# A change to a kernel

A Trainium2 kernel in raw Bass. Each change is traced through the code before it is run; then its result is given, and at the end why.

## The reference

~~~python
import numpy as np
import jax
import jax.numpy as jnp
def _softmax(x, axis=-1):
    return jax.nn.softmax(x, axis=axis)
def _gelu(x):
    return jax.nn.gelu(x, approximate=True)
def _silu(x):
    return jax.nn.silu(x)
def _sigmoid(x):
    return jax.nn.sigmoid(x)
def _layernorm(x, axis=-1, eps=1e-05):
    m = jnp.mean(x, axis=axis, keepdims=True)
    v = jnp.var(x, axis=axis, keepdims=True)
    return (x - m) / jnp.sqrt(v + eps)
def _scatter_add(tgt, idx, src, axis=0):
    return tgt.at[idx].add(src)
def _segment_sum(src, seg, n):
    return jax.ops.segment_sum(src, seg, n)
kernel_name = 'mk_adj_preln_d1_adj_r2_279961'
def setup_inputs(seed: int=0):
    np.random.seed(seed)
    _w = jnp.asarray
    def _rec_inputs():
        import jax
        import jax.numpy as jnp
        _gk = jax.random.key(seed)
        x = -9.806e-05 + 1 * jax.random.normal(jax.random.fold_in(_gk, 1), (8192, 64), jnp.float32)
        _w = (1.0 + jnp.arange(8192, dtype=jnp.float32)) ** (-0.5)
        _w = _w / _w.mean()
        _pij = jnp.clip(0.000244141 * _w[:, None] * _w[None, :], 0.0, 1.0)
        _a = jax.random.uniform(jax.random.fold_in(_gk, 2), (8192, 8192)) < _pij
        adj = _a.astype(jnp.int32)
        return (x, adj)
    x, adj = _rec_inputs()
    def _L0_gnn_setup():
        import jax, jax.numpy as jnp
        import numpy as np
        ALPHA = 0.2
        MASK_VAL = -9000000000000000.0
        key = jax.random.key(seed)
        k1, k2, k3 = jax.random.split(key, 3)
        N, D = (4096, 64)
        h = jax.random.normal(k1, (N, D), dtype=jnp.float32)
        adj = jax.random.randint(k2, (N, N), 0, 2, dtype=jnp.int32)
        a = jax.random.normal(k3, (2 * D, 1), dtype=jnp.float32) * (1.414 / np.sqrt(D))
        return {'h': h, 'adj': adj, 'a': a}
    _L0_gnn_all = _L0_gnn_setup()
    _L0_gnn_in = {k: v for k, v in _L0_gnn_all.items() if k in ('a',)}
    del _L0_gnn_all
    return {'x': x, 'adj': adj, 'L0_gnn_a': _L0_gnn_in['a']}
def reference(x, adj, L0_gnn_a):
    import jax
    import jax.numpy as jnp
    def _L0_gnn_ref(h, adj, a):
        import jax, jax.numpy as jnp
        import numpy as np
        ALPHA = 0.2
        MASK_VAL = -9000000000000000.0
        D = h.shape[1]
        wh1 = h @ a[:D, :]
        wh2 = h @ a[D:, :]
        e = wh1 + wh2.T
        e = jnp.where(e > 0, e, ALPHA * e)
        scores = jnp.where(adj > 0, e, MASK_VAL)
        attention = jax.nn.softmax(scores, axis=1)
        h_prime = attention @ h
        return jax.nn.relu(h_prime)
    h = jnp.maximum(_layernorm(x, axis=-1), 0.0)
    x = x + _L0_gnn_ref(h, adj, L0_gnn_a)
    return x
_drawn_inputs = setup_inputs
def setup_inputs(seed=0):
    import zlib
    import numpy as np
    out = dict(_drawn_inputs(seed))
    spreads = {}
    factors = {}
    for name, (base, spread) in spreads.items():
        noise = np.random.default_rng([zlib.crc32(name.encode()), seed]).standard_normal(out[name].shape)
        drawn = base * np.exp(spread * noise) if base else spread * noise
        out[name] = jnp.asarray(drawn.astype(out[name].dtype))
    for name, factor in factors.items():
        out[name] = (out[name] * factor).astype(out[name].dtype)
    return out
~~~

## The kernel

This version passes the check below. Parts that the changes do not touch are left out, as marked.

~~~python
from contextlib import ExitStack
import concourse.bass as bass
from concourse import mybir
ALU = mybir.AluOpType
ACT = mybir.ActivationFunctionType
AX = mybir.AxisListType
F32 = mybir.dt.float32
BF16 = mybir.dt.bfloat16
F16 = mybir.dt.float16
I16 = mybir.dt.int16
I32 = mybir.dt.int32
RMAX = bass.bass_isa.ReduceOp.max
P = 128
LEAK = 0.2
EPS = 1e-5
BIG = 2.0 ** 64
LOW = 2.0 ** 11
SCALE = 2.0 ** 12
TILES = 4
ROWS = TILES * P
QUAD = 4
QCOLS = QUAD * P
SPAN = 10.0
SLOTS = 8
TURN_RING = 2
SIDE_RING = 4
SPLIT_RING = 4
GROUPS = 4
PART = 16
def gat_layer(nc, x, adj, a, out):
    N, D = x.shape
    NC = N // P
    NB = N // ROWS
    W = D + 1
    BODY = SLOTS * QUAD
    ITERS = NC // BODY
    GC = NC // GROUPS
    GCOLS = GC * P
    assert ITERS * BODY == NC and GCOLS == 2048 and ITERS == 2
    x_cols = x.rearrange("(c p) d -> p c d", p=P)
    out_rows = out.rearrange("(b t p) d -> p b t d", p=P, t=TILES)
    x_rows = x.rearrange("(b t p) d -> p b t d", p=P, t=TILES)
    adj_rows = adj.rearrange("(b t p) j -> p b t j", p=P, t=TILES)
    a_row = a.rearrange("k o -> o k")
    a_cols = a.rearrange("(k d) o -> d (k o)", k=2)
    with ExitStack() as ctx:
        def sb(name, shape, dt=F32):
            return ctx.enter_context(nc.sbuf_tensor(name, [P] + shape, dt))
        def sem(name):
            return ctx.enter_context(nc.semaphore(name))
        turned = ctx.enter_context(nc.psum_tensor("turned", [P, TURN_RING, QUAD * ROWS], BF16))
        acc = ctx.enter_context(nc.psum_tensor("acc", [P, TILES, 512], F32))
        halves = [turned[:].rearrange("p r n -> p (r n)").bitcast(F32), acc[:].rearrange("p t n -> p (t n)")]
        h = sb("h", [NC, D])
        x_block = sb("x_block", [TILES, D])
        ident = sb("ident", [P])
        ident_b = sb("ident_b", [P], BF16)
        s_row = sb("s_row", [N])
# ... lines 59 to 61 left out
        val1 = sb("val1", [NC, 2 * W], F16)
        val2 = sb("val2", [NC, 2 * W], F16)
        coef = sb("coef", [NC, 4])
        h_sum = sb("h_sum", [D])
        zero_w = sb("zero_w", [P], BF16)
        zero_v = sb("zero_v", [4 * W], BF16)
        edges = sb("edges", [SLOTS, TILES, QCOLS], BF16)
        side = sb("side", [SIDE_RING, QUAD * ROWS], BF16)
        split = sb("split", [SPLIT_RING, 2, QUAD * ROWS], BF16)
# ... lines 71 to 77 left out
        inv = sb("inv", [TILES])
        att = sb("att", [TILES, D])
        y = sb("y", [TILES, D])
        big = sb("big", [2, PART, W])
        prod = side[:].rearrange("p r n -> p (r n)").bitcast(F32).rearrange("p (c d) -> p c d", d=D)
        h_t = split[:].rearrange("p r k n -> p (r k n)").bitcast(F32)
        a_b = sb("a_b", [2 * D])
        a_c = sb("a_c", [2])
        a_rep = sb("a_rep", [P])
        ones = sb("ones", [P])
        mean = sb("mean", [NC])
        var = sb("var", [NC])
        std = sb("std", [NC])
        quo = sb("quo", [NC])
        rstd = sb("rstd", [NC])
        s = sb("s", [NC])
        hs_part = sb("hs_part", [GROUPS])
        hs_col = sb("hs_col", [1])
        hs_diag = sb("hs_diag", [D])
        ext = sb("ext", [2])
        top = sb("top", [2])
        wide = sb("wide", [1])
        wide_i = sb("wide_i", [1], I32)
        neg_t = sb("neg_t", [NC])
        eb = sb("eb", [2])
        bexp = sb("bexp", [NC])
        dexp = sb("dexp", [NC])
        xs, xm, x1, x2 = mean, var, std, quo
        e1 = sb("e1", [NC])
        e2 = sb("e2", [NC])
        x_in = [sem(f"x_in{i}") for i in range(2)]
        a_in = sem("a_in")
        ident_zero = sem("ident_zero")
        ident_set = sem("ident_set")
        consts_set = sem("consts_set")
        a_rep_set = sem("a_rep_set")
        centred = sem("centred")
        squared = sem("squared")
        var_ready = sem("var_ready")
        std_ready = sem("std_ready")
        h_ready = sem("h_ready")
        h_turned = sem("h_turned")
        h_t_ready = sem("h_t_ready")
        s_spread = sem("s_spread")
        s_row_ready = sem("s_row_ready")
        t_big_ready = sem("t_big_ready")
        ext_ready = sem("ext_ready")
        top_ready = sem("top_ready")
        wide_ready = sem("wide_ready")
        exp_bias = sem("exp_bias")
        exp_ready = sem("exp_ready")
        big_ready = sem("big_ready")
        near_ready = sem("near_ready")
        values_ready = sem("values_ready")
        diag_ready = sem("diag_ready")
        s_cols = sem("s_cols")
        s_ready = sem("s_ready")
        row_args = sem("row_args")
        row_exp = sem("row_exp")
        coef_ready = sem("coef_ready")
# ... lines 138 to 154 left out
        half = [slice(0, NC // 2), slice(NC // 2, NC)]
        part = [slice(i, i + PART) for i in range(0, NC, PART)]
# ... lines 157 to 165 left out
        def attend(eng, b, first=False):
# ... lines 167 to 174 left out
                eng.wait_ge(y_done, b)
            eng.tensor_tensor(att[:], filled[:], inv[:].unsqueeze(2).to_broadcast([P, TILES, D]),
                              ALU.mult).then_inc(att_done, 1)
        def flat(ap):
            return ap.rearrange("p a b c -> p (a b c)").bitcast(F32)
        room = flat(split[:])
        run, marked, m_row, score = (room[:, i * ROWS:(i + 1) * ROWS] for i in range(4))
# ... lines 182 to 185 left out
        g_edges = edges[:, SLOTS - 1]
        g_turned = turned[:, 0, 0:ROWS]
        QUADS = NC // QUAD
# ... lines 189 to 220 left out
        def general_act(act):
            with act.Fori(0, NB * NC) as n:
                act.wait_ge(g_score, 4 * n + 4)
                act.activation(weight, score, ACT.Exp).then_inc(g_exp, 1)
        def general_pe(pe):
            pe.sem_inc(g_turn, QUAD)
            pe.sem_inc(g_used, 1)
            def turn_chunk(b, half_pass, u, c):
                pe.wait_ge(g_read, ((b * 2 + half_pass) * QUADS + u) * QUAD + c + 1)
                for k in range(TILES):
                    ins = pe.transpose(g_turned[:, k * P:(k + 1) * P], g_edges[:, k, c * P:(c + 1) * P], ident_b[:])
                ins.then_inc(g_turn, 1)
            with pe.Fori(0, NB) as b:
                with pe.Fori(0, QUADS) as u:
# ... lines 235 to 335 left out
        @block.sync
        def _(sp):
            for i in range(2):
                sp.dma_start(h[:, half[i]], x_cols[:, half[i]]).then_inc(x_in[i], 16)
            sp.dma_start(a_b[:], a_row.to_broadcast([P, 2 * D])).then_inc(a_in, 16)
            with nc.allow_non_contiguous_dma(reason="128 numbers"):
                sp.dma_start(a_c[0:D, :], a_cols).then_inc(a_in, 16)
            sp.wait_ge(wide_ready, 1)
            with sp.If(sp.value_load(wide_i[0:1, 0:1], min_val=0, max_val=1) == 0):
                sp.dma_start(x_block[:], x_rows[:, 0]).then_inc(x_block_in, 16)
                with sp.Fori(0, NB - 1) as b:
                    sp.wait_ge(y_done, b + 1)
                    sp.dma_start(out_rows[:, b], y[:]).then_inc(y_out, 16)
                    sp.dma_start(x_block[:], x_rows[:, b + 1]).then_inc(x_block_in, 16)
                sp.wait_ge(y_done, NB)
                sp.dma_start(out_rows[:, NB - 1], y[:]).then_inc(y_out, 16)
                sp.wait_ge(y_out, 16 * NB)
            with sp.Else():
                general_sp(sp)
        @block.gpsimd
        def _(pool):
            def load(b, it, slot):
                col = it * (BODY * P) + slot * QCOLS
                pool.dma_start(edges[:, slot], adj_rows[:, b, :, bass.ds(col, QCOLS)]).then_inc(slot_in[slot], 16)
            def loads(b, it):
                for slot in range(SLOTS):
                    pool.wait_ge(turn_done, (b * ITERS + it - 1) * SLOTS + slot + 1)
                    load(b, it, slot)
            pool.memset(ident[:], 0.0).then_inc(ident_zero, 1)
            pool.memset(ident_b[:], 0.0).then_inc(ident_zero, 1)
            pool.wait_ge(ident_zero, 2)
            for eye in (ident, ident_b):
                pool.affine_select(out=eye[:], in_=eye[:], compare_op=ALU.not_equal, fill=1.0, base=0,
                                   pattern=[[-1, P]], channel_multiplier=1).then_inc(ident_set, 1)
            for slot in range(SLOTS):
                load(0, 0, slot)
            pool.wait_ge(ext_ready, 2)
            pool.partition_all_reduce(top[:], ext[:], P, RMAX).then_inc(top_ready, 1)
            pool.wait_ge(wide_ready, 1)
            with pool.If(pool.value_load(wide_i[0:1, 0:1], min_val=0, max_val=1) == 0):
                loads(0, 1)
                pool.wait_ge(coef_ready, 4)
                pool.wait_ge(s_ready, 2)
                loads(1, 0)
                combine(pool, 0)
                loads(1, 1)
                attend(pool, 0, first=True)
                with pool.Fori(2, NB) as b:
                    loads(b, 0)
                    combine(pool, b - 1)
                    loads(b, 1)
                    attend(pool, b - 1)
            with pool.Else():
                general_pool(pool)
        @block.scalar
        def _(act):
            for i in range(2):
                act.wait_ge(centred, i + 1)
                act.activation(prod[:, half[i]], h[:, half[i]], ACT.Square).then_inc(squared, 1)
            act.wait_ge(var_ready, 1)
            act.activation(std[:], var[:], ACT.Sqrt).then_inc(std_ready, 1)
            for g in range(GROUPS):
                act.wait_ge(h_turned, g + 1)
                act.activation(h_t[0:D, g * GCOLS:(g + 1) * GCOLS], halves[g % 2][0:D, :], ACT.Copy,
                               accum_out=hs_part[0:D, g:g + 1]).then_inc(h_t_ready, 1)
            def take_s_row(g):
                act.wait_ge(s_spread, g + 1)
                act.activation(s_row[:, g * GCOLS:(g + 1) * GCOLS], halves[g % 2], ACT.Copy).then_inc(s_row_ready, 1)
            def nearest(i):
                for k, val in ((0, val1), (1, val2)):
                    act.wait_ge(big_ready, 2 * i + k + 1)
                    act.activation(val[:, part[i], 0:W], big[:, k], ACT.Copy, scale=1.0 / LOW).then_inc(near_ready, 1)
            take_s_row(0)
            act.wait_ge(exp_bias, 2)
            act.activation(bexp[:], t[:], ACT.Exp, bias=eb[:, 0:1], scale=1.0).then_inc(exp_ready, 1)
            act.activation(dexp[:], t[:], ACT.Exp, bias=eb[:, 1:2], scale=LEAK).then_inc(exp_ready, 1)
            take_s_row(1)
            nearest(0)
            nearest(1)
            take_s_row(2)
            take_s_row(3)
            act.wait_ge(wide_ready, 1)
            with act.If(act.value_load(wide_i[0:1, 0:1], min_val=0, max_val=1) == 0):
                act.sem_inc(drained, TILES)
                act.wait_ge(t_big_ready, 1)
                act.wait_ge(s_row_ready, GROUPS)
                def take_block(b, k):
                    act.activation(s_block[:, k], s_row[:, bass.ds(b * ROWS, ROWS)], ACT.Copy).then_inc(block_ready, 1)
                def body(b, k, it, first=False, drain_at=None, ahead=True):
                    if it == 0:
                        act.wait_ge(block_ready, b + 1)
                    for g in range(SLOTS):
                        if it == 1 and g == SLOTS // 2 and ahead:
                            take_block(b + 1, 1 - k)
                        q, r = (b * ITERS + it) * SLOTS + g, g % SIDE_RING
                        if not first or g >= SIDE_RING:
                            act.wait_ge(split_done, q - SIDE_RING + 1)
                        for c in range(QUAD):
                            chunk = it * BODY + g * QUAD + c
                            ins = act.activation(side[:, r, c * ROWS:(c + 1) * ROWS], s_block[:, k],
                                                 ACT.Relu, bias=t_big[:, chunk:chunk + 1], scale=BIG)
                        ins.then_inc(side_done, 1)
                        if g == drain_at:
                            drain(b - 1)
                def drain(b):
                    for k in range(TILES):
                        if k < TILES - 1:
                            act.wait_ge(tile_done, b * (TILES - 1) + k + 1)
                        else:
                            act.wait_ge(used, (b + 1) * ITERS * SLOTS)
                        act.activation(sums[:, k], acc[:, k, 0:4 * W].rearrange("p (k w) -> p k w", w=W),
                                       ACT.Copy).then_inc(drained, 1)
                take_block(0, 0)
                body(0, 0, 0, first=True)
                nearest(2)
                nearest(3)
                act.wait_ge(row_args, 2)
                act.activation(e1[:], x1[:], ACT.Exp).then_inc(row_exp, 1)
                act.activation(e2[:], x2[:], ACT.Exp).then_inc(row_exp, 1)
                body(0, 0, 1)
                body(1, 1, 0, drain_at=DRAIN_AT)
                body(1, 1, 1)
                def rows(b, k, ahead=True):
                    act.wait_ge(att_done, b - 1)
                    body(b, k, 0, drain_at=DRAIN_AT)
                    body(b, k, 1, ahead=ahead)
# ... lines 462 to 466 left out
                act.wait_ge(att_done, NB - 1)
                drain(NB - 1)
            with act.Else():
                general_act(act)
        @block.tensor
        def _(pe):
            pe.wait_ge(ident_set, 2)
            for g in range(GROUPS):
                pe.wait_ge(h_ready, g // 2 + 1)
                if g >= 2:
                    pe.wait_ge(h_t_ready, g - 1)
                for c in range(GC):
                    ins = pe.transpose(halves[g % 2][0:D, c * P:(c + 1) * P], h[:, g * GC + c, :], ident[:])
                ins.then_inc(h_turned, 1)
            pe.wait_ge(a_rep_set, 1)
            for g in range(GROUPS):
                pe.wait_ge(h_t_ready, max(g + 1, min(GROUPS, g + 3)))
                if g >= 2:
                    pe.wait_ge(s_row_ready, g - 1)
                for n in range(GCOLS // 512):
                    ins = pe.matmul(halves[g % 2][:, n * 512:(n + 1) * 512], a_rep[0:D, :],
                                    h_t[0:D, g * GCOLS + n * 512:g * GCOLS + (n + 1) * 512], start=True, stop=True)
                ins.then_inc(s_spread, 1)
            def turn(b, it, g):
                pe.wait_ge(slot_in[g], (b * ITERS + it + 1) * 16)
                for c in range(QUAD):
                    for k in range(TILES):
                        o = c * ROWS + k * P
                        ins = pe.transpose(turned[:, g % TURN_RING, o:o + P], edges[:, g, k, c * P:(c + 1) * P],
                                           ident_b[:])
                ins.then_inc(turn_done, 1)
            def add(b, it, g, last_quad):
                pe.wait_ge(split_done, (b * ITERS + it) * SLOTS + g + 1)
                for k in range(TILES):
                    for c in range(QUAD):
                        chunk, o = it * BODY + g * QUAD + c, c * ROWS + k * P
                        for m, val in ((0, val1), (1, val2)):
                            ins = pe.matmul(acc[:, k, m * 2 * W:(m + 1) * 2 * W], split[:, g % SPLIT_RING, m, o:o + P],
                                            val[:, chunk, :], start=False, stop=last_quad and c == QUAD - 1,
                                            skip_group_check=True)
                    if last_quad and k < TILES - 1:
                        ins.then_inc(tile_done, 1)
                ins.then_inc(used, 1)
            def body(b, it, ahead):
                for g in range(SLOTS):
                    n = g + TURN_RING
                    if n < SLOTS or ahead:
                        pe.wait_ge(split_done, (b * ITERS + it) * SLOTS + g + 1)
                        if n < SLOTS:
                            turn(b, it, n)
                        else:
                            turn(*ahead, n - SLOTS)
                    if it == 0 and g == 0:
                        for k in range(TILES):
                            pe.wait_ge(drained, b * TILES + k + 1)
                            pe.matmul(acc[:, k, 0:4 * W], zero_w[:], zero_v[:], start=True, stop=False,
                                      skip_group_check=True)
                    add(b, it, g, it == ITERS - 1 and g == SLOTS - 1)
            pe.wait_ge(s_row_ready, 3)
            for g in range(TURN_RING):
                turn(0, 0, g)
            pe.wait_ge(s_row_ready, 4)
            for c in range(NC):
                pe.matmul(acc[:, 0, c:c + 1], h_t[0:D, c * P:(c + 1) * P], a_c[0:D, 0:1], start=True, stop=True)
            pe.wait_ge(diag_ready, 1)
            pe.matmul(acc[:, 1, 0:D], ones[0:D, :], hs_diag[0:D, :], start=True, stop=True).then_inc(s_cols, 1)
            pe.wait_ge(wide_ready, 1)
            with pe.If(pe.value_load(wide_i[0:1, 0:1], min_val=0, max_val=1) == 0):
                pe.wait_ge(consts_set, 3)
                pe.wait_ge(s_ready, 2)
                pe.wait_ge(values_ready, 4)
                body(0, 0, (0, 1))
                pe.wait_ge(values_ready, 8)
# ... lines 540 to 548 left out
        def _(v):
            steps = [0]
            def link(ins):
                steps[0] += 1
                ins.then_inc(dve_seq, 1)
                v.wait_ge(dve_seq, steps[0])
            def per_chunk(ap, n):
                return ap.unsqueeze(2).to_broadcast([P, ap.shape[1], n])
# ... lines 557 to 566 left out
                v.wait_ge(squared, i + 1)
                link(v.tensor_reduce(var[:, half[i]], prod[:, half[i]], AX.X, ALU.add))
            v.tensor_scalar(var[:], var[:], 1.0 / D, EPS, ALU.mult, ALU.add).then_inc(var_ready, 1)
            v.wait_ge(consts_set, 3)
            v.wait_ge(a_in, 32)
            v.tensor_scalar(a_rep[0:D, :], ones[0:D, :], a_c[0:D, 0:1], None, ALU.mult).then_inc(a_rep_set, 1)
            v.wait_ge(std_ready, 1)
            link(v.reciprocal(quo[:], std[:]))
            link(v.tensor_tensor(quo[:], quo[:], var[:], ALU.mult))
# ... lines 576 to 579 left out
            for i in range(2):
                v.scalar_tensor_tensor(out=h[:, half[i]], in0=h[:, half[i]], scalar=0.0,
                                       in1=per_chunk(rstd[:, half[i]], D), op0=ALU.max, op1=ALU.mult).then_inc(h_ready, 1)
            v.wait_ge(h_ready, 2)
            link(v.tensor_tensor(prod[:], h[:], a_b[:, D:2 * D].unsqueeze(1).to_broadcast([P, NC, D]), ALU.mult))
            link(v.tensor_reduce(t[:], prod[:], AX.X, ALU.add))
            v.tensor_reduce(ext[:, 0:1], t[:], AX.X, ALU.max).then_inc(ext_ready, 1)
            link(v.tensor_scalar(neg_t[:], t[:], -1.0, None, ALU.mult))
            v.tensor_reduce(ext[:, 1:2], neg_t[:], AX.X, ALU.max).then_inc(ext_ready, 1)
            v.tensor_scalar(t_big[:], t[:], BIG, None, ALU.mult).then_inc(t_big_ready, 1)
            v.wait_ge(h_t_ready, GROUPS)
            link(v.tensor_reduce(hs_col[0:D, :], hs_part[0:D, :], AX.X, ALU.add))
            v.wait_ge(ident_set, 2)
            v.tensor_scalar(hs_diag[0:D, :], ident[0:D, 0:D], hs_col[0:D, 0:1], None, ALU.mult).then_inc(diag_ready, 1)
            v.wait_ge(top_ready, 1)
            v.tensor_scalar(eb[:, 0:1], top[:, 0:1], -1.0, None, ALU.mult).then_inc(exp_bias, 1)
            v.tensor_scalar(eb[:, 1:2], top[:, 0:1], -LEAK, None, ALU.mult).then_inc(exp_bias, 1)
            link(v.tensor_tensor(wide[:], top[:, 0:1], top[:, 1:2], ALU.add))
            v.tensor_scalar(wide_i[:], wide[:], SPAN, None, ALU.is_gt).then_inc(wide_ready, 1)
            v.wait_ge(exp_ready, 2)
            v.tensor_scalar(bexp[:], bexp[:], SCALE * LOW, None, ALU.mult)
            link(v.tensor_scalar(dexp[:], dexp[:], SCALE * LOW, None, ALU.mult))
            def values(i):
                for k, e in ((0, bexp), (1, dexp)):
                    if i:
                        v.wait_ge(values_ready, 2 * i - 1 + k)
                    v.tensor_copy(big[:, k, :, D], e[:, part[i]])
                    v.tensor_tensor(big[:, k, :, 0:D], h[:, part[i]], per_chunk(e[:, part[i]], D),
                                    ALU.mult).then_inc(big_ready, 1)
                for k, val in ((0, val1), (1, val2)):
                    v.wait_ge(near_ready, 2 * i + k + 1)
                    v.scalar_tensor_tensor(out=val[:, part[i], W:2 * W], in0=val[:, part[i], 0:W], scalar=-LOW,
                                           in1=big[:, k], op0=ALU.mult, op1=ALU.add).then_inc(values_ready, 1)
            values(0)
            values(1)
            def body(b, it, first=False, invert_at=None, finish_at=None, early=False):
                for g in range(SLOTS):
                    q, r = (b * ITERS + it) * SLOTS + g, g % SPLIT_RING
                    edge = turned[:, g % TURN_RING].bitcast(F16)
                    v.wait_ge(turn_done, q + 1)
                    v.wait_ge(side_done, q + 1)
                    if not first or g >= SPLIT_RING:
                        v.wait_ge(used, q - SPLIT_RING + 1)
                    v.tensor_tensor(split[:, r, 1], edge, side[:, g % SIDE_RING], ALU.is_gt).then_inc(neg_done, 1)
                    v.wait_ge(neg_done, q + 1)
                    v.tensor_tensor(split[:, r, 0], edge, split[:, r, 1].bitcast(I16), ALU.is_gt).then_inc(split_done, 1)
                    if g == invert_at:
                        invert(b - 1)
                    if g == finish_at:
                        if not early:
                            v.wait_ge(y_out, 16 * (b - 1))
                        finish(b - 1)
# ... lines 632 to 639 left out
            def finish(b):
                v.wait_ge(att_done, b + 1)
                v.wait_ge(x_block_in, 16 * (b + 1))
                v.scalar_tensor_tensor(out=y[:], in0=att[:], scalar=0.0, in1=x_block[:],
                                       op0=ALU.max, op1=ALU.add).then_inc(y_done, 1)
            v.wait_ge(s_cols, 1)
            v.tensor_copy(s[:], acc[:, 0, 0:NC]).then_inc(s_ready, 1)
            v.tensor_copy(h_sum[:], acc[:, 1, 0:D]).then_inc(s_ready, 1)
            v.wait_ge(wide_ready, 1)
            with v.If(v.value_load(wide_i[0:1, 0:1], min_val=0, max_val=1) == 0):
                body(0, 0, first=True)
                values(2)
                values(3)
                v.wait_ge(s_ready, 2)
                link(v.tensor_scalar(xs[:], s[:], top[:, 0:1], None, ALU.add))
                link(v.scalar_tensor_tensor(out=xm[:], in0=xs[:], scalar=LEAK, in1=xs[:], op0=ALU.mult, op1=ALU.max))
                v.tensor_tensor(x1[:], xs[:], xm[:], ALU.subtract).then_inc(row_args, 1)
                v.scalar_tensor_tensor(out=x2[:], in0=xs[:], scalar=LEAK, in1=xm[:], op0=ALU.mult,
                                       op1=ALU.subtract).then_inc(row_args, 1)
                v.wait_ge(row_exp, 2)
                for k, e in ((0, e1), (2, e2)):
                    v.tensor_copy(coef[:, :, k], e[:]).then_inc(coef_ready, 1)
                    v.tensor_scalar(coef[:, :, k + 1], e[:], 1.0 / LOW, None, ALU.mult).then_inc(coef_ready, 1)
                body(0, 1)
                body(1, 0)
                body(1, 1, invert_at=1, finish_at=3, early=True)
                with v.Fori(2, NB) as b:
# ... lines 667 to 673 left out
            with v.Else():
                general_v(v)
    return nc
DRAIN_AT = 1
def kernel(**inputs):
    import numpy as _np
    import concourse.bacc as _bacc
    from concourse import mybir as _mybir
    from concourse.bass_utils import run_bass_kernel_spmd as _run
    nc = _bacc.Bacc("TRN2", target_bir_lowering=False, num_devices=1)
    arrays, args = {}, []
    for name in ("x", "adj", "L0_gnn_a"):
        v = _np.ascontiguousarray(inputs[name])
        arrays[f"in_{name}"] = v
        args.append(nc.dram_tensor(f"in_{name}", v.shape, _mybir.dt.from_np(v.dtype), kind="ExternalInput").ap())
    out = nc.dram_tensor("out", inputs["x"].shape, _mybir.dt.float32, kind="ExternalOutput").ap()
    gat_layer(nc, *args, out)
    r = _run(nc, [arrays], core_ids=[0])
    return r.results[0]["out"]
~~~

## The check

Each version is built for the chip and then run in the instruction-level simulator with its race detector on. The run must end, and the outputs must be finite and agree with the reference within bounds. A version can fail by a data race, a semaphore race, a deadlock, NaN or inf, wrong values, a read of memory that it has not written, or a refusal by the build. The simulator fills memory that was never written with NaN and refuses most reads of bytes that still belong to an earlier tile.

## Change 1, to the kernel above

~~~diff
--- before.py
+++ after.py
@@ -22,11 +22,13 @@
 QCOLS = QUAD * P
 SPAN = 10.0
 SLOTS = 8
+DRAIN_AT = 1
 TURN_RING = 2
 SIDE_RING = 4
 SPLIT_RING = 4
-GROUPS = 4
+GROUPS = 8
 PART = 16
+ROW_EARLY = 3
 def gat_layer(nc, x, adj, a, out):
     N, D = x.shape
     NC = N // P
@@ -36,13 +38,13 @@
     ITERS = NC // BODY
     GC = NC // GROUPS
     GCOLS = GC * P
-    assert ITERS * BODY == NC and GCOLS == 2048 and ITERS == 2
-    x_cols = x.rearrange("(c p) d -> p c d", p=P)
-    out_rows = out.rearrange("(b t p) d -> p b t d", p=P, t=TILES)
-    x_rows = x.rearrange("(b t p) d -> p b t d", p=P, t=TILES)
-    adj_rows = adj.rearrange("(b t p) j -> p b t j", p=P, t=TILES)
+    HC = 512 // D
+    assert ITERS * BODY == NC and GCOLS == 1024 and ITERS == 2 and TILES == QUAD
+    x_cols = x.rearrange("(q p c) d -> p q c d", p=P, c=QUAD)
+    out_rows = out.rearrange("(b p t) d -> p b t d", p=P, t=TILES)
+    x_rows = x.rearrange("(b p t) d -> p b t d", p=P, t=TILES)
+    adj_rows = adj.rearrange("(b p t) j -> p b t j", p=P, t=TILES)
     a_row = a.rearrange("k o -> o k")
-    a_cols = a.rearrange("(k d) o -> d (k o)", k=2)
     with ExitStack() as ctx:
         def sb(name, shape, dt=F32):
             return ctx.enter_context(nc.sbuf_tensor(name, [P] + shape, dt))
@@ -50,7 +52,7 @@
             return ctx.enter_context(nc.semaphore(name))
         turned = ctx.enter_context(nc.psum_tensor("turned", [P, TURN_RING, QUAD * ROWS], BF16))
         acc = ctx.enter_context(nc.psum_tensor("acc", [P, TILES, 512], F32))
-        halves = [turned[:].rearrange("p r n -> p (r n)").bitcast(F32), acc[:].rearrange("p t n -> p (t n)")]
+        row_psum = acc[:].rearrange("p t n -> p (t n)")
         h = sb("h", [NC, D])
         x_block = sb("x_block", [TILES, D])
         ident = sb("ident", [P])
@@ -78,12 +80,11 @@
         inv = sb("inv", [TILES])
         att = sb("att", [TILES, D])
         y = sb("y", [TILES, D])
-        big = sb("big", [2, PART, W])
+        big = sb("big", [2, 2, PART, W])
         prod = side[:].rearrange("p r n -> p (r n)").bitcast(F32).rearrange("p (c d) -> p c d", d=D)
-        h_t = split[:].rearrange("p r k n -> p (r k n)").bitcast(F32)
+        prod_t = split[:].rearrange("p r k n -> p (r k n)").bitcast(F32)[:, 0:NC * D].rearrange("p (c d) -> p c d", d=D)
         a_b = sb("a_b", [2 * D])
-        a_c = sb("a_c", [2])
-        a_rep = sb("a_rep", [P])
+        s_t = sb("s_t", [P])
         ones = sb("ones", [P])
         mean = sb("mean", [NC])
         var = sb("var", [NC])
@@ -91,9 +92,6 @@
         quo = sb("quo", [NC])
         rstd = sb("rstd", [NC])
         s = sb("s", [NC])
-        hs_part = sb("hs_part", [GROUPS])
-        hs_col = sb("hs_col", [1])
-        hs_diag = sb("hs_diag", [D])
         ext = sb("ext", [2])
         top = sb("top", [2])
         wide = sb("wide", [1])
@@ -110,14 +108,17 @@
         ident_zero = sem("ident_zero")
         ident_set = sem("ident_set")
         consts_set = sem("consts_set")
-        a_rep_set = sem("a_rep_set")
         centred = sem("centred")
         squared = sem("squared")
         var_ready = sem("var_ready")
         std_ready = sem("std_ready")
         h_ready = sem("h_ready")
-        h_turned = sem("h_turned")
-        h_t_ready = sem("h_t_ready")
+        prod_t_ready = sem("prod_t_ready")
+        h_added = sem("h_added")
+        h_sum_ready = sem("h_sum_ready")
+        s_ready = sem("s_ready")
+        s_turned = sem("s_turned")
+        s_t_ready = sem("s_t_ready")
         s_spread = sem("s_spread")
         s_row_ready = sem("s_row_ready")
         t_big_ready = sem("t_big_ready")
@@ -126,12 +127,10 @@
         wide_ready = sem("wide_ready")
         exp_bias = sem("exp_bias")
         exp_ready = sem("exp_ready")
+        exp_scaled = sem("exp_scaled")
         big_ready = sem("big_ready")
         near_ready = sem("near_ready")
         values_ready = sem("values_ready")
-        diag_ready = sem("diag_ready")
-        s_cols = sem("s_cols")
-        s_ready = sem("s_ready")
         row_args = sem("row_args")
         row_exp = sem("row_exp")
         coef_ready = sem("coef_ready")
@@ -175,6 +174,14 @@
                 eng.wait_ge(y_done, b)
             eng.tensor_tensor(att[:], filled[:], inv[:].unsqueeze(2).to_broadcast([P, TILES, D]),
                               ALU.mult).then_inc(att_done, 1)
+        def make_big(eng, i):
+            for k, e in ((0, bexp), (1, dexp)):
+                if i >= 2:
+                    eng.wait_ge(values_ready, 2 * (i - 2) + k + 1)
+                eng.tensor_copy(big[:, i % 2, k, :, D], e[:, part[i]])
+                eng.tensor_tensor(big[:, i % 2, k, :, 0:D], h[:, part[i]],
+                                  e[:, part[i]].unsqueeze(2).to_broadcast([P, PART, D]),
+                                  ALU.mult).then_inc(big_ready, 1)
         def flat(ap):
             return ap.rearrange("p a b c -> p (a b c)").bitcast(F32)
         room = flat(split[:])
@@ -228,7 +235,7 @@
             def turn_chunk(b, half_pass, u, c):
                 pe.wait_ge(g_read, ((b * 2 + half_pass) * QUADS + u) * QUAD + c + 1)
                 for k in range(TILES):
-                    ins = pe.transpose(g_turned[:, k * P:(k + 1) * P], g_edges[:, k, c * P:(c + 1) * P], ident_b[:])
+                    ins = pe.transpose(g_turned[:, k * P:(k + 1) * P], g_edges[:, k, c::QUAD], ident_b[:])
                 ins.then_inc(g_turn, 1)
             with pe.Fori(0, NB) as b:
                 with pe.Fori(0, QUADS) as u:
@@ -336,10 +343,10 @@
         @block.sync
         def _(sp):
             for i in range(2):
-                sp.dma_start(h[:, half[i]], x_cols[:, half[i]]).then_inc(x_in[i], 16)
+                quads = slice(i * NC // QUAD // 2, (i + 1) * NC // QUAD // 2)
+                sp.dma_start(h[:, half[i]].rearrange("p (q c) d -> p q c d", c=QUAD),
+                             x_cols[:, quads]).then_inc(x_in[i], 16)
             sp.dma_start(a_b[:], a_row.to_broadcast([P, 2 * D])).then_inc(a_in, 16)
-            with nc.allow_non_contiguous_dma(reason="128 numbers"):
-                sp.dma_start(a_c[0:D, :], a_cols).then_inc(a_in, 16)
             sp.wait_ge(wide_ready, 1)
             with sp.If(sp.value_load(wide_i[0:1, 0:1], min_val=0, max_val=1) == 0):
                 sp.dma_start(x_block[:], x_rows[:, 0]).then_inc(x_block_in, 16)
@@ -357,8 +364,8 @@
             def load(b, it, slot):
                 col = it * (BODY * P) + slot * QCOLS
                 pool.dma_start(edges[:, slot], adj_rows[:, b, :, bass.ds(col, QCOLS)]).then_inc(slot_in[slot], 16)
-            def loads(b, it):
-                for slot in range(SLOTS):
+            def loads(b, it, slots=range(SLOTS)):
+                for slot in slots:
                     pool.wait_ge(turn_done, (b * ITERS + it - 1) * SLOTS + slot + 1)
                     load(b, it, slot)
             pool.memset(ident[:], 0.0).then_inc(ident_zero, 1)
@@ -369,13 +376,28 @@
                                    pattern=[[-1, P]], channel_multiplier=1).then_inc(ident_set, 1)
             for slot in range(SLOTS):
                 load(0, 0, slot)
+            pool.wait_ge(a_in, 16)
+            for i in range(2):
+                pool.wait_ge(h_ready, i + 1)
+                pool.tensor_tensor(prod_t[:, half[i]], h[:, half[i]],
+                                   a_b[:, D:2 * D].unsqueeze(1).to_broadcast([P, NC // 2, D]),
+                                   ALU.mult).then_inc(prod_t_ready, 1)
             pool.wait_ge(ext_ready, 2)
             pool.partition_all_reduce(top[:], ext[:], P, RMAX).then_inc(top_ready, 1)
+            pool.wait_ge(exp_scaled, 2)
+            make_big(pool, 1)
             pool.wait_ge(wide_ready, 1)
             with pool.If(pool.value_load(wide_i[0:1, 0:1], min_val=0, max_val=1) == 0):
-                loads(0, 1)
+                for i in (2, 3):
+                    make_big(pool, i)
+                    for k, val in ((0, val1), (1, val2)):
+                        pool.wait_ge(big_ready, 2 * i + k + 1)
+                        pool.tensor_scalar(val[:, part[i], 0:W], big[:, i % 2, k], 1.0 / LOW, None,
+                                           ALU.mult).then_inc(near_ready, 1)
+                    loads(0, 1, range(2 * (i - 2), 2 * (i - 1)))
+                loads(0, 1, range(4, SLOTS))
                 pool.wait_ge(coef_ready, 4)
-                pool.wait_ge(s_ready, 2)
+                pool.wait_ge(h_sum_ready, 1)
                 loads(1, 0)
                 combine(pool, 0)
                 loads(1, 1)
@@ -394,34 +416,32 @@
                 act.activation(prod[:, half[i]], h[:, half[i]], ACT.Square).then_inc(squared, 1)
             act.wait_ge(var_ready, 1)
             act.activation(std[:], var[:], ACT.Sqrt).then_inc(std_ready, 1)
-            for g in range(GROUPS):
-                act.wait_ge(h_turned, g + 1)
-                act.activation(h_t[0:D, g * GCOLS:(g + 1) * GCOLS], halves[g % 2][0:D, :], ACT.Copy,
-                               accum_out=hs_part[0:D, g:g + 1]).then_inc(h_t_ready, 1)
             def take_s_row(g):
                 act.wait_ge(s_spread, g + 1)
-                act.activation(s_row[:, g * GCOLS:(g + 1) * GCOLS], halves[g % 2], ACT.Copy).then_inc(s_row_ready, 1)
+                act.activation(s_row[:, g * GCOLS:(g + 1) * GCOLS], row_psum[:, g % 2 * GCOLS:(g % 2 + 1) * GCOLS],
+                               ACT.Copy).then_inc(s_row_ready, 1)
             def nearest(i):
                 for k, val in ((0, val1), (1, val2)):
                     act.wait_ge(big_ready, 2 * i + k + 1)
-                    act.activation(val[:, part[i], 0:W], big[:, k], ACT.Copy, scale=1.0 / LOW).then_inc(near_ready, 1)
-            take_s_row(0)
+                    act.activation(val[:, part[i], 0:W], big[:, i % 2, k], ACT.Copy,
+                                   scale=1.0 / LOW).then_inc(near_ready, 1)
+            act.wait_ge(s_turned, 1)
+            act.activation(s_t[0:NC, :], acc[0:NC, TILES - 1, 0:P], ACT.Copy).then_inc(s_t_ready, 1)
+            for g in range(ROW_EARLY):
+                take_s_row(g)
             act.wait_ge(exp_bias, 2)
             act.activation(bexp[:], t[:], ACT.Exp, bias=eb[:, 0:1], scale=1.0).then_inc(exp_ready, 1)
             act.activation(dexp[:], t[:], ACT.Exp, bias=eb[:, 1:2], scale=LEAK).then_inc(exp_ready, 1)
-            take_s_row(1)
+            take_s_row(ROW_EARLY)
             nearest(0)
-            nearest(1)
-            take_s_row(2)
-            take_s_row(3)
             act.wait_ge(wide_ready, 1)
             with act.If(act.value_load(wide_i[0:1, 0:1], min_val=0, max_val=1) == 0):
                 act.sem_inc(drained, TILES)
                 act.wait_ge(t_big_ready, 1)
-                act.wait_ge(s_row_ready, GROUPS)
+                act.wait_ge(s_row_ready, 1)
                 def take_block(b, k):
                     act.activation(s_block[:, k], s_row[:, bass.ds(b * ROWS, ROWS)], ACT.Copy).then_inc(block_ready, 1)
-                def body(b, k, it, first=False, drain_at=None, ahead=True):
+                def body(b, k, it, first=False, drain_at=None, ahead=True, between=None):
                     if it == 0:
                         act.wait_ge(block_ready, b + 1)
                     for g in range(SLOTS):
@@ -437,6 +457,8 @@
                         ins.then_inc(side_done, 1)
                         if g == drain_at:
                             drain(b - 1)
+                        if between and g in between:
+                            between[g]()
                 def drain(b):
                     for k in range(TILES):
                         if k < TILES - 1:
@@ -446,13 +468,18 @@
                         act.activation(sums[:, k], acc[:, k, 0:4 * W].rearrange("p (k w) -> p k w", w=W),
                                        ACT.Copy).then_inc(drained, 1)
                 take_block(0, 0)
-                body(0, 0, 0, first=True)
-                nearest(2)
-                nearest(3)
-                act.wait_ge(row_args, 2)
-                act.activation(e1[:], x1[:], ACT.Exp).then_inc(row_exp, 1)
-                act.activation(e2[:], x2[:], ACT.Exp).then_inc(row_exp, 1)
-                body(0, 0, 1)
+                def row_exps():
+                    act.wait_ge(row_args, 2)
+                    act.activation(e1[:], x1[:], ACT.Exp).then_inc(row_exp, 1)
+                    act.activation(e2[:], x2[:], ACT.Exp).then_inc(row_exp, 1)
+                def after_first():
+                    take_s_row(ROW_EARLY + 1)
+                    nearest(1)
+                    for g in range(ROW_EARLY + 2, GROUPS):
+                        take_s_row(g)
+                body(0, 0, 0, first=True, between={0: after_first})
+                body(0, 0, 1, between={1: row_exps})
+                act.wait_ge(s_row_ready, GROUPS)
                 body(1, 1, 0, drain_at=DRAIN_AT)
                 body(1, 1, 1)
                 def rows(b, k, ahead=True):
@@ -467,33 +494,20 @@
                 act.wait_ge(att_done, NB - 1)
                 drain(NB - 1)
             with act.Else():
+                take_s_row(ROW_EARLY + 1)
+                nearest(1)
+                for g in range(ROW_EARLY + 2, GROUPS):
+                    take_s_row(g)
                 general_act(act)
         @block.tensor
         def _(pe):
             pe.wait_ge(ident_set, 2)
-            for g in range(GROUPS):
-                pe.wait_ge(h_ready, g // 2 + 1)
-                if g >= 2:
-                    pe.wait_ge(h_t_ready, g - 1)
-                for c in range(GC):
-                    ins = pe.transpose(halves[g % 2][0:D, c * P:(c + 1) * P], h[:, g * GC + c, :], ident[:])
-                ins.then_inc(h_turned, 1)
-            pe.wait_ge(a_rep_set, 1)
-            for g in range(GROUPS):
-                pe.wait_ge(h_t_ready, max(g + 1, min(GROUPS, g + 3)))
-                if g >= 2:
-                    pe.wait_ge(s_row_ready, g - 1)
-                for n in range(GCOLS // 512):
-                    ins = pe.matmul(halves[g % 2][:, n * 512:(n + 1) * 512], a_rep[0:D, :],
-                                    h_t[0:D, g * GCOLS + n * 512:g * GCOLS + (n + 1) * 512], start=True, stop=True)
-                ins.then_inc(s_spread, 1)
             def turn(b, it, g):
                 pe.wait_ge(slot_in[g], (b * ITERS + it + 1) * 16)
                 for c in range(QUAD):
                     for k in range(TILES):
                         o = c * ROWS + k * P
-                        ins = pe.transpose(turned[:, g % TURN_RING, o:o + P], edges[:, g, k, c * P:(c + 1) * P],
-                                           ident_b[:])
+                        ins = pe.transpose(turned[:, g % TURN_RING, o:o + P], edges[:, g, k, c::QUAD], ident_b[:])
                 ins.then_inc(turn_done, 1)
             def add(b, it, g, last_quad):
                 pe.wait_ge(split_done, (b * ITERS + it) * SLOTS + g + 1)
@@ -522,18 +536,28 @@
                             pe.matmul(acc[:, k, 0:4 * W], zero_w[:], zero_v[:], start=True, stop=False,
                                       skip_group_check=True)
                     add(b, it, g, it == ITERS - 1 and g == SLOTS - 1)
-            pe.wait_ge(s_row_ready, 3)
             for g in range(TURN_RING):
                 turn(0, 0, g)
-            pe.wait_ge(s_row_ready, 4)
-            for c in range(NC):
-                pe.matmul(acc[:, 0, c:c + 1], h_t[0:D, c * P:(c + 1) * P], a_c[0:D, 0:1], start=True, stop=True)
-            pe.wait_ge(diag_ready, 1)
-            pe.matmul(acc[:, 1, 0:D], ones[0:D, :], hs_diag[0:D, :], start=True, stop=True).then_inc(s_cols, 1)
+            pe.wait_ge(consts_set, 3)
+            for c in range(0, NC, HC):
+                pe.wait_ge(h_ready, c // (NC // 2) + 1)
+                ins = pe.matmul(acc[:, 0, :], ones[:], h[:, c:c + HC, :], start=c == 0, stop=c == NC - HC)
+            ins.then_inc(h_added, 1)
+            pe.wait_ge(s_ready, 1)
+            pe.transpose(acc[0:NC, TILES - 1, 0:P], s[:], ident[:]).then_inc(s_turned, 1)
+            pe.wait_ge(s_t_ready, 1)
+            pe.wait_ge(h_sum_ready, 1)
+            for g in range(GROUPS):
+                if g >= 2:
+                    pe.wait_ge(s_row_ready, g - 1)
+                for c in range(g * GC, (g + 1) * GC):
+                    o = c % (2 * GC) * P
+                    ins = pe.matmul(row_psum[:, o:o + P], ident[0:NC, c:c + 1].to_broadcast([NC, P]), s_t[0:NC, :],
+                                    start=True, stop=True)
+                ins.then_inc(s_spread, 1)
             pe.wait_ge(wide_ready, 1)
             with pe.If(pe.value_load(wide_i[0:1, 0:1], min_val=0, max_val=1) == 0):
-                pe.wait_ge(consts_set, 3)
-                pe.wait_ge(s_ready, 2)
+                pe.wait_ge(s_row_ready, GROUPS)
                 pe.wait_ge(values_ready, 4)
                 body(0, 0, (0, 1))
                 pe.wait_ge(values_ready, 8)
@@ -567,9 +591,6 @@
                 v.wait_ge(squared, i + 1)
                 link(v.tensor_reduce(var[:, half[i]], prod[:, half[i]], AX.X, ALU.add))
             v.tensor_scalar(var[:], var[:], 1.0 / D, EPS, ALU.mult, ALU.add).then_inc(var_ready, 1)
-            v.wait_ge(consts_set, 3)
-            v.wait_ge(a_in, 32)
-            v.tensor_scalar(a_rep[0:D, :], ones[0:D, :], a_c[0:D, 0:1], None, ALU.mult).then_inc(a_rep_set, 1)
             v.wait_ge(std_ready, 1)
             link(v.reciprocal(quo[:], std[:]))
             link(v.tensor_tensor(quo[:], quo[:], var[:], ALU.mult))
@@ -580,39 +601,36 @@
             for i in range(2):
                 v.scalar_tensor_tensor(out=h[:, half[i]], in0=h[:, half[i]], scalar=0.0,
                                        in1=per_chunk(rstd[:, half[i]], D), op0=ALU.max, op1=ALU.mult).then_inc(h_ready, 1)
+            v.wait_ge(a_in, 16)
             v.wait_ge(h_ready, 2)
-            link(v.tensor_tensor(prod[:], h[:], a_b[:, D:2 * D].unsqueeze(1).to_broadcast([P, NC, D]), ALU.mult))
-            link(v.tensor_reduce(t[:], prod[:], AX.X, ALU.add))
+            link(v.tensor_tensor(prod[:], h[:], a_b[:, 0:D].unsqueeze(1).to_broadcast([P, NC, D]), ALU.mult))
+            v.tensor_reduce(s[:], prod[:], AX.X, ALU.add).then_inc(s_ready, 1)
+            v.wait_ge(h_added, 1)
+            v.tensor_reduce(h_sum[:], acc[:, 0, :].rearrange("p (c d) -> p d c", d=D), AX.X,
+                            ALU.add).then_inc(h_sum_ready, 1)
+            v.wait_ge(prod_t_ready, 2)
+            link(v.tensor_reduce(t[:], prod_t[:], AX.X, ALU.add))
             v.tensor_reduce(ext[:, 0:1], t[:], AX.X, ALU.max).then_inc(ext_ready, 1)
             link(v.tensor_scalar(neg_t[:], t[:], -1.0, None, ALU.mult))
             v.tensor_reduce(ext[:, 1:2], neg_t[:], AX.X, ALU.max).then_inc(ext_ready, 1)
             v.tensor_scalar(t_big[:], t[:], BIG, None, ALU.mult).then_inc(t_big_ready, 1)
-            v.wait_ge(h_t_ready, GROUPS)
-            link(v.tensor_reduce(hs_col[0:D, :], hs_part[0:D, :], AX.X, ALU.add))
-            v.wait_ge(ident_set, 2)
-            v.tensor_scalar(hs_diag[0:D, :], ident[0:D, 0:D], hs_col[0:D, 0:1], None, ALU.mult).then_inc(diag_ready, 1)
             v.wait_ge(top_ready, 1)
             v.tensor_scalar(eb[:, 0:1], top[:, 0:1], -1.0, None, ALU.mult).then_inc(exp_bias, 1)
             v.tensor_scalar(eb[:, 1:2], top[:, 0:1], -LEAK, None, ALU.mult).then_inc(exp_bias, 1)
             link(v.tensor_tensor(wide[:], top[:, 0:1], top[:, 1:2], ALU.add))
             v.tensor_scalar(wide_i[:], wide[:], SPAN, None, ALU.is_gt).then_inc(wide_ready, 1)
             v.wait_ge(exp_ready, 2)
-            v.tensor_scalar(bexp[:], bexp[:], SCALE * LOW, None, ALU.mult)
-            link(v.tensor_scalar(dexp[:], dexp[:], SCALE * LOW, None, ALU.mult))
-            def values(i):
-                for k, e in ((0, bexp), (1, dexp)):
-                    if i:
-                        v.wait_ge(values_ready, 2 * i - 1 + k)
-                    v.tensor_copy(big[:, k, :, D], e[:, part[i]])
-                    v.tensor_tensor(big[:, k, :, 0:D], h[:, part[i]], per_chunk(e[:, part[i]], D),
-                                    ALU.mult).then_inc(big_ready, 1)
+            v.tensor_scalar(bexp[:], bexp[:], SCALE * LOW, None, ALU.mult).then_inc(exp_scaled, 1)
+            v.tensor_scalar(dexp[:], dexp[:], SCALE * LOW, None, ALU.mult).then_inc(exp_scaled, 1)
+            v.wait_ge(exp_scaled, 2)
+            make_big(v, 0)
+            def rest(i):
                 for k, val in ((0, val1), (1, val2)):
                     v.wait_ge(near_ready, 2 * i + k + 1)
                     v.scalar_tensor_tensor(out=val[:, part[i], W:2 * W], in0=val[:, part[i], 0:W], scalar=-LOW,
-                                           in1=big[:, k], op0=ALU.mult, op1=ALU.add).then_inc(values_ready, 1)
-            values(0)
-            values(1)
-            def body(b, it, first=False, invert_at=None, finish_at=None, early=False):
+                                           in1=big[:, i % 2, k], op0=ALU.mult, op1=ALU.add).then_inc(values_ready, 1)
+            rest(0)
+            def body(b, it, first=False, invert_at=None, finish_at=None, early=False, between=None):
                 for g in range(SLOTS):
                     q, r = (b * ITERS + it) * SLOTS + g, g % SPLIT_RING
                     edge = turned[:, g % TURN_RING].bitcast(F16)
@@ -623,6 +641,8 @@
                     v.tensor_tensor(split[:, r, 1], edge, side[:, g % SIDE_RING], ALU.is_gt).then_inc(neg_done, 1)
                     v.wait_ge(neg_done, q + 1)
                     v.tensor_tensor(split[:, r, 0], edge, split[:, r, 1].bitcast(I16), ALU.is_gt).then_inc(split_done, 1)
+                    if between and g in between:
+                        between[g]()
                     if g == invert_at:
                         invert(b - 1)
                     if g == finish_at:
@@ -642,25 +662,22 @@
                 v.wait_ge(x_block_in, 16 * (b + 1))
                 v.scalar_tensor_tensor(out=y[:], in0=att[:], scalar=0.0, in1=x_block[:],
                                        op0=ALU.max, op1=ALU.add).then_inc(y_done, 1)
-            v.wait_ge(s_cols, 1)
-            v.tensor_copy(s[:], acc[:, 0, 0:NC]).then_inc(s_ready, 1)
-            v.tensor_copy(h_sum[:], acc[:, 1, 0:D]).then_inc(s_ready, 1)
-            v.wait_ge(wide_ready, 1)
-            with v.If(v.value_load(wide_i[0:1, 0:1], min_val=0, max_val=1) == 0):
-                body(0, 0, first=True)
-                values(2)
-                values(3)
-                v.wait_ge(s_ready, 2)
+            def row_arguments():
                 link(v.tensor_scalar(xs[:], s[:], top[:, 0:1], None, ALU.add))
                 link(v.scalar_tensor_tensor(out=xm[:], in0=xs[:], scalar=LEAK, in1=xs[:], op0=ALU.mult, op1=ALU.max))
                 v.tensor_tensor(x1[:], xs[:], xm[:], ALU.subtract).then_inc(row_args, 1)
                 v.scalar_tensor_tensor(out=x2[:], in0=xs[:], scalar=LEAK, in1=xm[:], op0=ALU.mult,
                                        op1=ALU.subtract).then_inc(row_args, 1)
+            def row_factors():
                 v.wait_ge(row_exp, 2)
                 for k, e in ((0, e1), (2, e2)):
                     v.tensor_copy(coef[:, :, k], e[:]).then_inc(coef_ready, 1)
                     v.tensor_scalar(coef[:, :, k + 1], e[:], 1.0 / LOW, None, ALU.mult).then_inc(coef_ready, 1)
-                body(0, 1)
+            rest(1)
+            v.wait_ge(wide_ready, 1)
+            with v.If(v.value_load(wide_i[0:1, 0:1], min_val=0, max_val=1) == 0):
+                body(0, 0, first=True, between={4: lambda: rest(2), 6: lambda: rest(3)})
+                body(0, 1, between={0: row_arguments, 3: row_factors})
                 body(1, 0)
                 body(1, 1, invert_at=1, finish_at=3, early=True)
                 with v.Fori(2, NB) as b:
@@ -674,7 +691,6 @@
             with v.Else():
                 general_v(v)
     return nc
-DRAIN_AT = 1
 def kernel(**inputs):
     import numpy as _np
     import concourse.bacc as _bacc
~~~

### Trace

1. The hunks, in order.
- Constants: `GROUPS` 4→8 (`GC`=8, `GCOLS`=1024), `ROW_EARLY`=3.
- Layout: node index becomes q*512 + p*4 + c, for x, out and adj.
- `halves` becomes `row_psum` over `acc`; `h_t` becomes `prod_t` over `split`; `big` gets two buffers; `s_t` is added.
- Semaphores: `h_added`, `h_sum_ready`, `s_turned`, `s_t_ready`, `prod_t_ready`, `exp_scaled` added; `diag_ready`, `s_cols` and others removed.
- `make_big(eng, i)` is shared by two engines and increments `big_ready`.
- Transposes of edges read `c::QUAD`.
- SP: `a_in` now reaches 16 only.
- Pool: computes `prod_t`, `make_big(pool, 1)`, then parts 2 and 3 with `near_ready`.
- ACT: `s_t`, row groups, `nearest(0)`, then `nearest(1)` inside `after_first`.
- PE: column sums in bank 0, transpose of `s` in bank 3, broadcasts of `s_t`.
- DVE: s from `prod`, `h_sum` from PSUM, `make_big(v, 0)`, `rest(0..3)`.

2. Layout. `h[p, 4q+c]` holds node 512q+4p+c. An edge transpose of `c::QUAD` puts column 4p+c of the quad on partition p, which is chunk 4q+c. Rows `(b p t)` give tile t, partition p the node 512b+4p+t. `s_row[:, c*128+p]` = s[p, c], so block b, offset t*128+p is the same node. The printed mapping is consistent.

3. PSUM before the main loop. Eight matmuls, c = 0, 8, ..., 56, each 512 fp32 columns, accumulate in bank 0 with `start` only at c=0. That matches the Trainium skill's PSUM rule that the first matmul of a group clears the bank's bits and the rest add. DVE reads bank 0 after `h_added` 1. Meanwhile PE writes bank 3, another bank, and ACT reads bank 3 after `s_turned`. Broadcasts into banks 0-1 (g even) and 2-3 (g odd) follow `pe.wait_ge(s_t_ready, 1)` and `pe.wait_ge(h_sum_ready, 1)`. For g=2, `s_row_ready` ≥ 1 frees banks 0-1; for g=7, ≥ 6 frees banks 2-3. The zeroing matmuls in `body` follow `s_row_ready` ≥ 8. No conflict here.

4. Operands. `s[:]` is [128, 64] with `ident` giving [64, 128]; `s_t[0:64]` is written by ACT before use. Stationary `ident[0:64, c:c+1]` broadcast to [64, 128] selects row c of `s_t` into every output partition. Pool touches only SBUF: `prod_t`, `big`, `val1`, `val2`. These are legal for their memories.

5. Aliases. `prod` lies on `side`; could ACT overwrite it while DVE reduces it? ACT waits `s_turned`, PE waited `s_ready`, and that increment is on the reduce. Ordered. `prod_t` lies on `split`; its reduce precedes DVE's own first `split` write through `link`. The general branch's use of `split` is left out.

6. Space. The growth is `big`, 8320 to 16640 bytes, plus `s_t` 512 less about 800 removed. The visible tensors add to about 191 KB in decimal, against about 212,800 bytes. Some buffers are on left-out lines, so the full total cannot be formed, but the margin is not narrow.

7. Progress. PE's branch needs `s_row_ready` 8 and `values_ready` 4. ACT supplies groups 4 to 7 and `nearest(1)` after side g=0, which has no `split_done` wait. DVE's `rest(1)` needs `near_ready` 4, coming from that same `nearest(1)`. Pool's part 2 needs `values_ready` 2, from `rest(0)`; part 3 needs 4, from `rest(1)`. DVE body g=4 then runs `rest(2)`. No cycle is visible.

8. Does `big_ready` name its producer? The increments are: DVE `make_big(v, 0)`, two; Pool `make_big(pool, 1)`, two; Pool parts 2 and 3, four. ACT's `nearest(0)` waits `big_ready` ≥ 1 and ≥ 2, meaning DVE's two. What holds Pool back? Pool runs `pool.wait_ge(exp_scaled, 2)` and then `make_big(pool, 1)`. DVE runs `v.wait_ge(exp_scaled, 2)` and then `make_big(v, 0)`. Both start from the same event; for i=1 the `if i >= 2` wait is skipped. Pool waits for nothing from `make_big(v, 0)`.

9. Running it: after `exp_scaled`=2, either engine may post first. If Pool posts its k=0, ACT sees `big_ready`=1 and reads `big[:, 0, 0]`, which DVE may still be writing. With DVE k=0 and Pool k=0 posted, the value is 2 and ACT reads `big[:, 0, 1]` before DVE's k=1 multiply is done. DVE's faster elementwise rate makes the first post likely to be its own, but that is timing, not order. The second case is close even on expected speeds: two DVE multiplies of 1024 elements against one on Pool at roughly twice the time, by the Trainium skill's GPSIMD comparison. The wait for 1 or 2 can be met by different increments.

10. Does the same hold for `near_ready`? ACT posts 1-2 for part 0 and 3-4 for part 1; Pool posts for part 2 after `values_ready` ≥ 2, which `rest(0)` supplies. Pool's `big_ready` ≥ 5 wait closes on its own and DVE's increments. ACT's `nearest(1)` sits behind the branch, side g=0 and `take_s_row(4)`, none of which Pool waits for. DVE's `rest(1)` waits `near_ready` ≥ 3, so Pool's part-2 increment can satisfy it while `val1[:, part[1], 0:W]` is unwritten. This is the same fault a second time.

11. `values_ready` is incremented only by DVE, and `exp_scaled` only by DVE. Those counts are sound. `a_in` is awaited at 16 with one remaining DMA, so that full count is right.

12. Ranking: the shared `big_ready` is met first, at `nearest(0)`, and its unordered increments exist on every schedule. A stale read of `big` (a data race) is its consequence only under some timings. `near_ready` comes later. The forecast is a semaphore race, with a reported data race as the nearest alternative.

Verdict before the run: it fails with a semaphore race (chance of passing: 4 in 100).

### Result

The version failed with a semaphore race.

~~~text
SemaphoreRace: Activation (I-510) waits for semaphore $126 big_ready >= 1, which can be met by DVE (I-4145) (incremented it to 1) and also by Pool (I-145) (incremented it to 3), Pool (I-147) (incremented it to 4): on hardware the wait may pass after either.
~~~

## Trying a fix

Steps 8 and 9 found this: the wait for `big_ready >= 1` is ACT's in `nearest(0)`, DVE I-4145 is `make_big(v, 0)`, and Pool I-145 and I-147 are `make_big(pool, 1)`. Step 10's `near_ready` has the same slip. One semaphore per part gives each count one producer.

~~~diff
--- before.py
+++ after.py
@@ -129,6 +129,6 @@
         exp_ready = sem("exp_ready")
         exp_scaled = sem("exp_scaled")
-        big_ready = sem("big_ready")
-        near_ready = sem("near_ready")
+        big_ready = [sem(f"big_ready{i}") for i in range(4)]
+        near_ready = [sem(f"near_ready{i}") for i in range(4)]
         values_ready = sem("values_ready")
         row_args = sem("row_args")
@@ -182,5 +182,5 @@
                 eng.tensor_tensor(big[:, i % 2, k, :, 0:D], h[:, part[i]],
                                   e[:, part[i]].unsqueeze(2).to_broadcast([P, PART, D]),
-                                  ALU.mult).then_inc(big_ready, 1)
+                                  ALU.mult).then_inc(big_ready[i], 1)
         def flat(ap):
             return ap.rearrange("p a b c -> p (a b c)").bitcast(F32)
@@ -392,7 +392,7 @@
                     make_big(pool, i)
                     for k, val in ((0, val1), (1, val2)):
-                        pool.wait_ge(big_ready, 2 * i + k + 1)
+                        pool.wait_ge(big_ready[i], k + 1)
                         pool.tensor_scalar(val[:, part[i], 0:W], big[:, i % 2, k], 1.0 / LOW, None,
-                                           ALU.mult).then_inc(near_ready, 1)
+                                           ALU.mult).then_inc(near_ready[i], 1)
                     loads(0, 1, range(2 * (i - 2), 2 * (i - 1)))
                 loads(0, 1, range(4, SLOTS))
@@ -423,7 +423,7 @@
             def nearest(i):
                 for k, val in ((0, val1), (1, val2)):
-                    act.wait_ge(big_ready, 2 * i + k + 1)
+                    act.wait_ge(big_ready[i], k + 1)
                     act.activation(val[:, part[i], 0:W], big[:, i % 2, k], ACT.Copy,
-                                   scale=1.0 / LOW).then_inc(near_ready, 1)
+                                   scale=1.0 / LOW).then_inc(near_ready[i], 1)
             act.wait_ge(s_turned, 1)
             act.activation(s_t[0:NC, :], acc[0:NC, TILES - 1, 0:P], ACT.Copy).then_inc(s_t_ready, 1)
@@ -627,5 +627,5 @@
             def rest(i):
                 for k, val in ((0, val1), (1, val2)):
-                    v.wait_ge(near_ready, 2 * i + k + 1)
+                    v.wait_ge(near_ready[i], k + 1)
                     v.scalar_tensor_tensor(out=val[:, part[i], W:2 * W], in0=val[:, part[i], 0:W], scalar=-LOW,
                                            in1=big[:, i % 2, k], op0=ALU.mult, op1=ALU.add).then_inc(values_ready, 1)
~~~

`big_ready[0]` is posted only by DVE and the other three only by Pool; `near_ready[0]` and `near_ready[1]` only by ACT, the last two only by Pool. Each wait for `k + 1` therefore names one producer, and buffer reuse still goes through `values_ready`, posted by DVE alone. Six more semaphores should fit. The risk is a left-out line that uses either old name, or a second fault that the first hid in the reordered prologue. Chance of passing: 82 in 100.

The patched version passed the check.

The run confirms that the patched version passes the check; it was not run on a chip. The patch cures the fault: each wait now counts one engine's increments, and no new order is added between DVE and Pool. It gives up no overlap and no part of the change, only six more semaphores. The `near_ready` hunks were not tested alone, so their need rests on the code. The printed lines show no other place to mend.

## Why change 1 failed

The message shows that ACT's wait for 1 can pass on an increment that it does not count: Pool's two are ordered neither after that wait nor after the DVE increment that it counts. Before the change `values` ran on DVE alone and did every `big_ready` increment, so each count named one product.

A chip would be harmed on an unlucky schedule. The Trainium skill's architecture page says engines run in parallel, synchronise only through semaphores, and that unsynchronised access to the same memory is a real hazard.

The trace in hindsight. Steps 8 and 9 decided it, and they hold.

Step 10's second fault, Pool's part-2 `near_ready` increment meeting DVE's `rest(1)` wait for ≥ 3, follows from the code but is not in the message. Pool's part 2 waits for `rest(0)`, but not for `rest(1)` or for ACT's `nearest(1)`, so its increment comes neither after that wait nor after the ACT increments that the wait counts. In the earlier kernel ACT alone incremented `near_ready`. The patched version lacks the fault, since `near_ready[i]` separates the parts.

Step 5 left the general branch's use of `split` open, and step 6 could form only a partial space total. The patched version leaves both areas unchanged and passes the check.

To carry over. When work that increments one counting semaphore is divided between engines, list the producer of every count and ask whether the other engine can post first. An increment that a wait does not count is safe when it is ordered after the wait, or after the increments that the wait counts. Where neither holds, give each independently produced part its own semaphore or add one of those orders.
